# A change to a kernel

A Trainium2 kernel in raw Bass. Each change is traced through the code before it is run; then its result is given, and at the end why.

## The inputs

From the reference program:

~~~python
kernel_name = 'mk_flamingo_gated_d1_seqx_r4_635fb9'
~~~

The reference program's inputs, by name, type and shape:

~~~text
x: float32 [32, 128, 512]
ctx_512: float32 [32, 128, 128]
g_xattn: float32 [1]
g_ffn: float32 [1]
L0_xattn_Wq: float32 [2048, 512]
L0_xattn_w_kc_q: float32 [16, 128, 384]
L0_xattn_w_kc_kv: float32 [16, 128, 128]
L0_xattn_W_qr: float32 [16, 384, 64]
L0_xattn_W_kr: float32 [16, 128, 64]
L0_xattn_Wo: float32 [512, 2048]
L0_ffn_router: float32 [512, 8]
L0_ffn_w_up_gate: float32 [8, 512, 704]
L0_ffn_w_down: float32 [8, 352, 512]
L0_ffn_shared_w_up_gate: float32 [512, 2816]
L0_ffn_shared_w_down: float32 [1408, 512]
~~~

## The kernel

This version passes the check below. Parts that the changes do not touch are left out, as marked.

~~~python
from contextlib import ExitStack
import concourse.bass as bass
from concourse import mybir
F32 = mybir.dt.float32
BF16 = mybir.dt.bfloat16
I32 = mybir.dt.int32
ALU = mybir.AluOpType
ACT = mybir.ActivationFunctionType
AX = mybir.AxisListType
P = 128
NB = 32
S = 128
D = 512
KT = D // P
H = 16
R = 64
DQ = 384
NPAIR = H // 2
UPB = 4
NU = NB * UPB
NG = NB // 2
EPS = 1e-5
RSQRT_SEED = float(0x5F3759DF)
RSQRT_OPS = 17
E = 8
I = 352
CAP = 1280
J = 1408
JT = J // P
SLICE = KT * 2 * P + D
PIECE = SLICE // 2
IT = 3
IW = [P, P, I - 2 * P]
XW = KT * 2 * I + IT * D
XPIECE = XW // 4
TPX = CAP // P
NQ = E * TPX // 2
HI, LO = 0, 1
PASSES = ((HI, HI), (HI, LO), (LO, HI))
FIRST_STEP, LOOP_STEP, LOOPS, LAST_STEP = -24, 16, 5, 135
FFN_FIRST = 98
BODY = 16
def build(nc, x, kv_t, kv_n, gates, Wq, w_qk, W_qr, W_kr, w_kv, Wo_t, router, tables, ident, w_shared, w_expert,
          route_const, token_ids, out):
    ctx = ExitStack()
    with ctx:
        def sem(name):
            return ctx.enter_context(nc.semaphore(name))
        def bank(name):
            return ctx.enter_context(nc.psum_tensor(name, [P, 512], F32))
        ARENA = 52900
        arena = ctx.enter_context(nc.sbuf_tensor("arena", [P, ARENA], F32))
        taken = [0]
        def words(n):
            at = taken[0]
            taken[0] += n
            assert taken[0] <= ARENA, taken[0]
            return arena[:, at:at + n]
        def halves(region):
            return region.bitcast(BF16)
        ident_sb = words(P)
        table_sb = words(4 * P)
        router_sb = words(KT * E)
        gate_sb = words(2)
        tanh_sb = words(2)
        route_sb = words(2 * P + E)
        token_sb = words(NB).bitcast(I32)
        one, waited = words(1), words(16)
        zero_ids = words(E * CAP // P).bitcast(I32)
        logits = words(NB * E).rearrange("p (b e) -> p b e", e=E)
        slot_of = words(2 * NB).bitcast(I32).rearrange("p (b c) -> p b c", c=2)
        scatter_to = words(2 * NB).bitcast(I32).rearrange("p (b c) -> p b c", c=2)
        weight_of = words(2 * NB).rearrange("p (b c) -> p b c", c=2)
        bm_at = taken[0]
        B_region = words(2 * KT * H * R // 2)
        B_w = halves(B_region).rearrange("p (l t n) -> p l t n", l=2, t=KT)
        M_region = words(2 * H * D // 2)
        M_w = halves(M_region).rearrange("p (l h n) -> p l h n", l=2, h=H)
        BM_region = arena[:, bm_at:taken[0]]
        k_region = words(2 * NPAIR * 512)
        work_at = taken[0]
        Kr_w = halves(words(H * R)).rearrange("p (l n) -> p l n", l=2)
        q_region = words(2 * NPAIR * 256)
        qT = [halves(q_region[:, g * 2048:(g + 1) * 2048]).rearrange("p (l m n) -> p l m n", l=2, m=NPAIR)
              for g in range(2)]
        kblk = [halves(k_region[:, g * 4096:(g + 1) * 4096]).rearrange("p (l m b n) -> p l m b n", l=2, m=NPAIR, b=2)
                for g in range(2)]
        xT1_region = words(2 * KT * 256)
        xT1 = [halves(xT1_region[:, g * 1024:(g + 1) * 1024]).rearrange("p (l t n) -> p l t n", l=2, t=KT)
               for g in range(2)]
        kvT_region = words(2 * 256)
        kvT = [halves(kvT_region[:, g * 256:(g + 1) * 256]).rearrange("p (l n) -> p l n", l=2) for g in range(2)]
        kvN_region = words(2 * 256)
        kvN = [halves(kvN_region[:, g * 256:(g + 1) * 256]).rearrange("p (l b n) -> p l b n", l=2, b=2)
               for g in range(2)]
        kvT_raw = words(512).rearrange("p (r n) -> p r n", r=2)
        kvN_raw = words(256).rearrange("p (b n) -> p b n", b=2)
        rope_a = words(256)
        rope_b = words(256)
        prob_region = words(4 * 512)
        prob = prob_region.rearrange("p (u h n) -> p u h n", u=4, h=4)
        kr_at = taken[0]
        pT_region = words(512)
        pT = halves(pT_region).rearrange("p (l n) -> p l n", l=2)
        cT_region = words(512)
        cT = halves(cT_region).rearrange("p (l h n) -> p l h n", l=2, h=4)
        neg_max = words(16).rearrange("p (u h) -> p u h", u=4)
        den = words(16).rearrange("p (u h) -> p u h", u=4)
        rden = words(16).rearrange("p (u h) -> p u h", u=4)
        x_ln = words(2 * D).rearrange("p (b n) -> p b n", b=2)
        xn1 = words(2 * D).rearrange("p (b n) -> p b n", b=2)
        x1 = words(2 * D).rearrange("p (b n) -> p b n", b=2)
        factor_at = taken[0]
        xn2 = words(2 * D).rearrange("p (b n) -> p b n", b=2)
        xT32 = words(2 * D).rearrange("p (b n) -> p b n", b=2)
        xT2 = [halves(words(D)).rearrange("p (l t n) -> p l t n", l=2, t=KT) for _ in range(2)]
        stats = words(4 * 6).rearrange("p (c n) -> p c n", c=4)
        mean = words(4)
        mean_dif = words(4)
        var_eps = words(4)
        shifted = words(4)
        rstd = words(4)
        newton = words(4)
        work_region = arena[:, work_at:taken[0]]
        stage = words(2 * H * (D // 2 + 32))
        wqk_sb = stage[:, 0:3 * H * P].rearrange("p (t h k) -> p t h k", t=3, h=H)
        wqr_sb = stage[:, 3 * H * P:3 * H * (P + R)].rearrange("p (t h r) -> p t h r", t=3, h=H)
        Wq_sb = M_region.rearrange("p (h d) -> p h d", h=H)
        A_w = halves(prob_region[:, 0:H * R]).rearrange("p (l h r) -> p l h r", l=2, h=H)
        Wq_w = [halves(r).rearrange("p (l h d) -> p l h d", l=2, h=H // 2) for r in (k_region[:, 4096:], stage[:, 0:4096])]
        assert pT_region.shape == cT_region.shape
        kr_stage = arena[:, kr_at:kr_at + H * R]
        wo_wkv = words(4 * (D + P))
        mf_ring = wo_wkv.rearrange("p (s n) -> p s n", s=4)
        assert factor_at + 4 * (D + P) <= taken[0]
        mf_w = halves(arena[:, factor_at:factor_at + 4 * (D + P)]).rearrange("p (s l n) -> p s l n", s=4, l=2)
        wsh_raw = wo_wkv[:, 0:3 * PIECE].rearrange("p (s n) -> p s n", s=3)
        wsh = [halves(stage[:, i * SLICE:(i + 1) * SLICE]).rearrange("p (l n) -> p l n", l=2) for i in range(6)]
        wsh += [halves(k_region[:, i * SLICE:(i + 1) * SLICE]).rearrange("p (l n) -> p l n", l=2) for i in range(5)]
        wx = [halves(BM_region[:, i * XW:(i + 1) * XW]).rearrange("p (l n) -> p l n", l=2) for i in range(2)]
        spare = [BM_region[:, 2 * XW:], work_region]
        used = [0, 0]
        def reuse(n, r=1):
            at = used[r]
            used[r] += n
            assert used[r] <= spare[r].shape[1], (used, spare[r].shape)
            return spare[r][:, at:at + n]
# ... lines 148 to 172 left out
        score_bank = [bank("score0"), bank("score1")]
        t_bank = bank("t_bank")
        c_bank = bank("c_bank")
# ... lines 176 to 179 left out
        def piece_bank(q):
            return score_bank[1] if q % 2 == 1 and q < 8 else p_bank
# ... lines 182 to 187 left out
        x1_d = nc.dram_tensor("x1_d", [NB, S, D], F32, kind="Internal").ap()
        xn2_d = nc.dram_tensor("xn2_d", [NB, S, D], F32, kind="Internal").ap()
        xT2_d = nc.dram_tensor("xT2_d", [NB, P, 2 * D], BF16, kind="Internal").ap()
        y_d = nc.dram_tensor("y_d", [8, S, D], F32, kind="Internal").ap()
        slot_token_d = nc.dram_tensor("slot_token_d", [E * CAP, 1], I32, kind="Internal").ap()
        xrow_d = nc.dram_tensor("xrow_d", [E * CAP, D], F32, kind="Internal").ap()
# ... lines 194 to 200 left out
        wq_hi, wq_lo = sem("wq_hi"), [sem("wq_lo_even"), sem("wq_lo_odd")]
        mf_hi, mf_lo = sem("mf_hi"), sem("mf_lo")
        m_mm, m_hi, m_lo = sem("m_mm"), sem("m_hi"), sem("m_lo")
        tanh_done, kblk_zero = sem("tanh_done"), sem("kblk_zero")
        xln_in, kvt_in, kvn_in = sem("xln_in"), sem("kvt_in"), sem("kvn_in")
        xres_in = [sem("xres_in0"), sem("xres_in1")]
        x1_out = [sem("x1_out0"), sem("x1_out1")]
        xn2_out = [sem("xn2_out0"), sem("xn2_out1")]
        xT2_out = [sem("xT2_out0"), sem("xT2_out1")]
        scored, maxed, exped, inverted, normed = (sem("scored"), sem("maxed"), sem("exped"), sem("inverted"),
                                                  sem("normed"))
        pt_mm, pt_hi, pt_lo = sem("pt_mm"), sem("pt_hi"), sem("pt_lo")
        ct_mm, ct_hi, ct_lo = sem("ct_mm"), sem("ct_hi"), sem("ct_lo")
        o_mm, x1_done = sem("o_mm"), sem("x1_done")
        pr_mm, pr_hi, pr_lo = sem("pr_mm"), sem("pr_hi"), sem("pr_lo")
        ln_mm = {"l1": sem("l1_mm"), "l2": sem("l2_mm")}
        ln_up = {"l1": sem("l1_up"), "l2": sem("l2_up")}
        ln_lo = {"l1": sem("l1_lo"), "l2": sem("l2_lo")}
        lg_mm, lg_up = sem("lg_mm"), sem("lg_up")
        stat1, stat2 = sem("stat1"), sem("stat2")
        rsqrt_step, xn1_ready, xn2_ready = sem("rsqrt_step"), sem("xn1_ready"), sem("xn2_ready")
# ... lines 222 to 230 left out
        zeroed, ids_zero, scattered = sem("zeroed"), sem("ids_zero"), sem("scattered")
# ... lines 232 to 241 left out
        def wait(eng, s, c, per, it):
            if it is None:
                if c > 0:
                    eng.wait_ge(s, c)
            else:
                assert c > 0
                eng.wait_ge(s, it * per + c)
        def at(c, per, it):
            return c if it is None else it * per + c
        def run_steps(eng, step, last=LAST_STEP):
            for k in range(-12, LOOP_STEP):
                step(k, None)
            with eng.Fori(0, LOOPS) as it:
                for k in range(LOOP_STEP, LOOP_STEP + BODY):
                    step(k, it)
            for k in range(LOOP_STEP + BODY * LOOPS, last + 1):
                step(k, None)
        def within(i, n):
            return 0 <= i < n
        def run_shared(eng, step):
            for v in range(22, 33):
                step(v, None)
            with eng.Fori(0, 2) as it:
                for v in range(33, 55):
                    step(v, it)
            for v in range(77, 89):
                step(v, None)
        def run_experts(eng, step, first=-1):
            for k in range(first, 3):
                step(k, None)
            with eng.Fori(0, 3) as it:
                for k in range(3, 13):
                    step(k, it)
            for k in range(33, NQ + 1):
                step(k, None)
        def attention_over(eng):
            for s, c in ((o_mm, NB), (x1_done, NB), (lg_mm, NB), (lg_up, NB), (xn2_ready, NB), (ln_lo["l2"], NB),
                         (ropeN_step, 6 * NG)):
                eng.wait_ge(s, c)
            for p in range(2):
                for s in (x1_out, xn2_out, xT2_out):
                    eng.wait_ge(s[p], 16 * NB // 2)
        @block.sync
        def _(sp):
            def step(k, it):
                m = k % 8
                if m == 1:
                    g = (k + 23) // 8
                    if within(g, NG):
                        wait(sp, ropeT_step, 5 * g, 10, it)
                        sp.dma_start(kvT_raw, kv_t[at(g, 2, it)]).then_inc(kvt_in, 16)
                if m == 5:
                    g = (k + 11) // 8
                    if within(g, NG):
                        wait(sp, ropeN_step, 6 * g, 12, it)
                        sp.dma_start(kvN_raw, kv_n[at(g, 2, it)]).then_inc(kvn_in, 16)
                if k % 4 == 0 and within(k // 4 - 1, NB):
                    b = k // 4 - 1
                    wait(sp, x1_done, b + 1, 4, it)
                    sp.dma_start(x1_d[at(b, 4, it)], x1[:, b % 2, :]).then_inc(x1_out[b % 2], 16)
                if m == 2:
                    g = (k + 22) // 8
                    if within(g, NG):
                        wait(sp, xn1_ready, 2 * g, 4, it)
                        sp.dma_start(x_ln, x_g[at(g, 2, it)]).then_inc(xln_in, 16)
                    g = k // 8 - 1
                    for b in (2 * g, 2 * g + 1):
                        if within(b, NB):
                            wait(sp, xn2_ready, b + 1, 4, it)
                            sp.dma_start(xn2_d[at(b, 4, it)], xn2[:, b % 2, :]).then_inc(xn2_out[b % 2], 16)
                    for b in (2 * g + 2, 2 * g + 3):
                        if within(b, NB):
                            wait(sp, x1_out[b % 2], 16 * (b // 2), 32, it)
                            wait(sp, xn2_ready, b - 1, 4, it)
                            sp.dma_start(x1[:, b % 2, :], x[at(b, 4, it)]).then_inc(xres_in[b % 2], 16)
                if m in (6, 7):
                    b = 2 * (k // 8 - 1) + m - 6
                    if within(b, NB):
                        wait(sp, ln_lo["l2"], b + 1, 4, it)
                        sp.dma_start(xT2_d[at(b, 4, it)],
                                     xT2[b % 2].rearrange("p l t n -> p (l t n)")).then_inc(xT2_out[b % 2], 16)
                if -12 <= k < -8:
                    load_m(2 * (k + 12) + 8)
                    load_m(2 * (k + 12) + 9)
                if it is None and within(k - FFN_FIRST + 1, 12):
                    load_wsh(k - FFN_FIRST + 1)
            x_g = x.rearrange("(g b) s d -> g s b d", b=2)
            wo_h = Wo_t.rearrange("(h k) n -> h k n", h=H)
            def load_m(h):
                wait(sp, mf_lo, h - 3, 0, None)
                sp.dma_start(mf_ring[:, h % 4, 0:D], wo_h[h]).then_inc(wo_in[h % 4], 16)
                sp.dma_start(mf_ring[:, h % 4, D:], w_kv[h]).then_inc(wo_in[h % 4], 16)
            def load_wsh(n):
                sp.wait_ge(m_mm, H)
                wait(sp, wsh_lo, n - 2, 0, None)
                sp.dma_start(wsh_raw[:, n % 3, :], w_shared[n // 2, :, (n % 2) * PIECE:(n % 2 + 1) * PIECE])\
                    .then_inc(wsh_in[n % 3], 16)
            def load_wx(n, it):
                wait(sp, wx_lo, n - 1, 8, it)
                sp.dma_start(wx_raw[:, n % 2, :], w_x[at(n // 4, 2, it), n % 4]).then_inc(wx_in[n % 2], 16)
# ... lines 342 to 344 left out
            def load_a(c):
                heads = slice(4 * c, 4 * c + 4)
                sp.dma_start(wqk_sb[:, :, heads, :].rearrange("p t h k -> p t (h k)"), w_qk4[c]).then_inc(wa_in[c], 16)
                sp.dma_start(wqr_sb[:, :, heads, :].rearrange("p t h r -> p t (h r)"), W_qr4[c]).then_inc(wa_in[c], 16)
# ... lines 349 to 351 left out
            step(-23, None)
            sp.dma_start(ident_sb, ident).then_inc(table_in, 16)
            sp.dma_start(table_sb, tables).then_inc(table_in, 16)
            load_a(2)
# ... lines 356 to 370 left out
            sp.wait_ge(zeroed, 2)
            sp.dma_start(slot_token_d.rearrange("(p c) o -> p (c o)", p=P), zero_ids).then_inc(ids_zero, 16)
            xT2_g = xT2_d.rearrange("(g b) p n -> g p b n", b=4)
            for h in range(4, 8):
                load_m(h)
            run_steps(sp, step, NU - 2)
            sp.wait_ge(scored, NU)
            sp.dma_start(xs[0], xT2_g[0]).then_inc(xs_in[0], 16)
            for k in range(NU - 1, LAST_STEP + 1):
# ... lines 380 to 396 left out
            def load_ids(e, it):
                wait(sp, xt_mm, 5 * (e - 1), 10, it)
                sp.dma_start(ids[:, e % 2, :], ids_e[at(e, 2, it)]).then_inc(ids_in[e % 2], 16)
# ... lines 400 to 441 left out
            def store_out(t, c, it):
                wait(sp, comb_2, c + 1, 8, it)
                sp.dma_start(out[at(t, 8, it)], y_sb[:, t % 4, :]).then_inc(y_out, 16)
# ... lines 445 to 450 left out
        def _(pe):
            def step(k, it):
# ... lines 453 to 463 left out
                        for a, w in PASSES:
                            mm = pe.matmul(o_bank[b % 2][:, :], lhsT=cT[:, a, h, :], rhs=M_w[:, w, 4 * hg + h, :],
                                           start=(hg == 0 and n == 0), stop=(hg == 3 and n == 11))
                            n += 1
                    if hg == 3:
                        mm.then_inc(o_mm, 1)
                u = k + 1
                if within(u, NU):
                    g, b = u // 8, u // 4
                    wait(pe, pt_lo, u + 1, 16, it)
                    wait(pe, ct_lo, u, 16, it)
                    if u % 8 == 0:
                        wait(pe, ropeN_step, 6 * (g + 1), 12, it)
                    for n, (a, w) in enumerate(PASSES):
                        mm = pe.matmul(c_bank[:, :], lhsT=kvN[g % 2][:, a, b % 2, :], rhs=pT[:, w, :],
                                       start=(n == 0), stop=(n == 2))
                    mm.then_inc(ct_mm, 1)
                u = k + 2
                if within(u, NU):
                    wait(pe, normed, u + 1, 16, it)
                    wait(pe, pt_lo, u, 16, it)
                    for h in range(4):
                        mm = pe.transpose(t_bank[:, h * S:(h + 1) * S], prob[:, u % 4, h, :], ident_sb)
                    mm.then_inc(pt_mm, 1)
                u = k + 4
                if within(u, NU):
                    g, b, hg = u // 8, u // 4, u % 4
                    wait(pe, exped, u - 1, 16, it)
                    wait(pe, pr_lo, 8 * g + 2 * hg + 2, 16, it)
                    for pr in range(2):
                        mp = 2 * hg + pr
                        for n, (a, w) in enumerate(PASSES):
                            mm = pe.matmul(score_bank[u % 2][:, pr * 256:(pr + 1) * 256],
                                           lhsT=qT[g % 2][:, a, mp, (b % 2) * S:(b % 2 + 1) * S],
                                           rhs=kblk[g % 2][:, w, mp, b % 2, :], start=(n == 0), stop=(n == 2))
                    mm.then_inc(scored, 1)
                q = k + 12
                if within(q, 8 * NG):
# ... lines 502 to 529 left out
            def misc_free(t1, b, bl, it):
                for s, c, top in ((ln_lo["l1"], t1, NB), (ln_up["l2"], b, NB), (lg_up, bl, NB)):
                    wait(pe, s, min(c, top) if it is None else c, 4, it)
            def misc(k, it):
                m = k % 8
# ... lines 535 to 556 left out
            def ln_transposes(rows, done):
                for t in range(KT):
                    mm = pe.transpose(m_bank[:, t * P:(t + 1) * P], rows[:, t * P:(t + 1) * P], ident_sb)
                mm.then_inc(done, 1)
            def fuse_m(h):
                pe.wait_ge(mf_lo, h + 1)
                if h < 2:
                    pe.wait_ge(b_lo, 5 + h)
                else:
                    pe.wait_ge(m_lo, h - 1)
                for n, (a, w) in enumerate(PASSES):
                    mm = pe.matmul(o_bank[h % 2][:, :], lhsT=mf_w[:, h % 4, a, D:], rhs=mf_w[:, h % 4, w, 0:D],
                                   start=(n == 0), stop=(n == 2))
                mm.then_inc(m_mm, 1)
# ... lines 571 to 708 left out
            def shared_step(v, it):
                if 22 < v < 88:
                    gate_up(v, it)
                if v > 22:
                    down(v - 1, it)
            run_shared(pe, shared_step)
        @block.scalar
        def _(act):
            def step(k, it):
                m = k % 8
                u = k + 1
                if within(u, NU):
                    wait(act, ct_mm, u + 1, 16, it)
                    act.copy(cT[:, HI].rearrange("p h n -> p (h n)"), c_bank[:, :]).then_inc(ct_hi, 1)
                u = k + 2
                if within(u, NU):
                    wait(act, pt_mm, u + 1, 16, it)
                    act.copy(pT[:, HI, :], t_bank[:, :]).then_inc(pt_hi, 1)
                if k % 2 == 1:
                    upper_piece(k + 12, it)
                u = k + 4
                if within(u, NU):
                    wait(act, maxed, u + 1, 16, it)
                    for h in range(4):
                        mm = act.activation(prob[:, u % 4, h, :], score_bank[u % 2][:, h * S:(h + 1) * S], ACT.Exp,
                                            bias=neg_max[:, u % 4, h:h + 1], accum_out=den[:, u % 4, h:h + 1])
                    mm.then_inc(exped, 1)
                if k % 2 == 0:
                    upper_piece(k + 12, it)
                if -12 <= k < -4:
                    for h in (2 * (k + 12), 2 * (k + 12) + 1):
                        act.wait_ge(m_mm, h + 1)
                        act.copy(M_w[:, HI, h, :], o_bank[h % 2][:, :]).then_inc(m_hi, 1)
                    for h in (2 * (k + 12) + 4, 2 * (k + 12) + 5):
                        if h < H:
                            upper_mf(h)
                c = k // 8
                if m in (2, 3):
                    t1 = 2 * (c + 2) + m - 2
                    if within(t1, NB):
                        g = t1 // 2
                        wait(act, ln_mm["l1"], t1 + 1, 4, it)
                        act.copy(xT1[g % 2][:, HI, :, (t1 % 2) * S:(t1 % 2 + 1) * S],
                                 m_bank[:, :].rearrange("p (t n) -> p t n", t=KT)).then_inc(ln_up["l1"], 1)
                if m in (4, 5):
                    b = 2 * (c - 1) + m - 4
                    if within(b, NB):
                        wait(act, ln_mm["l2"], b + 1, 4, it)
                        wait(act, ln_lo["l2"], b - 1, 4, it)
                        wait(act, xT2_out[b % 2], 16 * (b // 2), 32, it)
                        act.copy(xT32[:, b % 2, :], m_bank[:, :])
                        act.copy(xT2[b % 2][:, HI].rearrange("p t n -> p (t n)"),
                                 m_bank[:, :]).then_inc(ln_up["l2"], 1)
                if m in (6, 7):
                    b = 2 * (c - 1) + m - 6
                    if within(b, NB):
                        wait(act, lg_mm, b + 1, 4, it)
                        act.copy(logits[:, b, :] if it is None else logits[:, bass.ds(at(b, 4, it), 1), :],
                                 m_bank[:, 0:E] if it is None else
                                 m_bank[:, 0:E].rearrange("p (o e) -> p o e", o=1)).then_inc(lg_up, 1)
                if it is None and within(k - FFN_FIRST, 12):
                    split_wsh(k - FFN_FIRST)
            def upper_mf(h):
                act.wait_ge(wo_in[h % 4], 32 * (h // 4 + 1))
                wait(act, m_mm, h - 3, 0, None)
                act.copy(mf_w[:, h % 4, HI, :], mf_ring[:, h % 4, :]).then_inc(mf_hi, 1)
            def upper_piece(q, it):
                if within(q, 8 * NG):
                    wait(act, pr_mm, q + 1, 16, it)
                    g, j = q // 8, q % 8
                    jp = slice(2 * (j // 2), 2 * (j // 2) + 2)
                    src = piece_bank(q)
                    if j % 2 == 0:
                        act.copy(qT[g % 2][:, HI, jp, :],
                                 src[:, :].rearrange("p (m n) -> p m n", m=2)).then_inc(pr_hi, 1)
                    else:
                        if q in (1, 9):
                            act.wait_ge(kblk_zero, 1 + q // 9)
                        for s in range(2):
                            i = act.copy(kblk[g % 2][s * R:(s + 1) * R, HI, jp, :, s * S:(s + 1) * S],
                                         src[s * R:(s + 1) * R, :].rearrange("p (m b n) -> p m b n", m=2, b=2))
                        i.then_inc(pr_hi, 1)
            def split_wsh(n):
                act.wait_ge(wsh_in[n % 3], 16 * (n // 3 + 1))
                act.copy(wsh[n // 2][:, HI, (n % 2) * PIECE:(n % 2 + 1) * PIECE], wsh_raw[:, n % 3, :])\
                    .then_inc(wsh_hi, 1)
            def split_wx(n, it):
                e, r = n // 4, n % 4
                wait(act, wx_in[n % 2], 16 * (n // 2 + 1), 64, it)
                if r == 0:
                    wait(act, xd_mm, 10 * (e - 1), 20, it)
                act.copy(wx[e % 2][:, HI, r * XPIECE:(r + 1) * XPIECE], wx_raw[:, n % 2, :]).then_inc(wx_hi, 1)
            def upper_a(half):
                act.wait_ge(a_mm, half + 1)
                act.copy(A_w[:, HI, 8 * half:8 * half + 8, :].rearrange("p h r -> p (h r)"),
                         ab_bank[half][:, :]).then_inc(a_hi, 1)
            def upper_wq(h):
                if h % 4 == 0:
                    act.wait_ge(wq_in[h // 4], 16)
                act.copy(Wq_w[h // 8][:, HI, h % 8, :], Wq_sb[:, h, :]).then_inc(wq_hi, 1)
            def upper_b(n):
                act.wait_ge(b_mm, n + 1)
                act.copy(B_w[:, HI, n % KT, (n // KT) * 512:(n // KT + 1) * 512],
                         ab_bank[(n + 2) % 4][:, :]).then_inc(b_hi, 1)
# ... lines 813 to 824 left out
            act.wait_ge(kr_in, 16)
            act.copy(Kr_w[:, HI, :], kr_stage).then_inc(kr_hi, 1)
            act.wait_ge(const_in, 64)
            act.activation(tanh_sb, gate_sb, ACT.Tanh).then_inc(tanh_done, 1)
            for n in range(4, 8):
                upper_b(n)
            def silu_step(v, it):
                wait(act, gu_mm, v + 1, 22, it)
                act.activation(silu[v % 2], gate_bank[v % 2][:, :], ACT.Silu).then_inc(silu_done, 1)
            run_steps(act, step, NU + 3)
            silu_step(0, None)
            for k in range(NU + 4, LAST_STEP + 1):
                step(k, None)
            silu_step(1, None)
            attention_over(act)
            for v in range(1, 22):
                if v == 4:
                    act.wait_ge(ranked, 1)
                    act.copy(rt_rank, gate_bank[0][:, 0:N8])
                    act.copy(rt_count, gate_bank[0][:, N8:2 * N8]).then_inc(rank_up, 1)
                if v > 1:
                    silu_step(v, None)
# ... lines 847 to 849 left out
                if v == 3:
                    act.wait_ge(gap_done, 1)
                    act.activation(rt_exp, rt_gap, ACT.Exp).then_inc(exp_done, 1)
                if 16 <= v < 20:
                    split_wx(v - 16, None)
# ... lines 855 to 874 left out
            def row_out(n1, it):
                wait(act, xd_mm, n1 + 1, 20, it)
                wait(act, xo_out[n1 % 4], 16 * (n1 // 4), 80, it)
                act.copy(xo[:, n1 % 4, :], xd_bank[n1 % 2][:, :]).then_inc(xo_up, 1)
            expert_step(-1, None)
            silu_step(22, None)
            run_experts(act, expert_step, 0)
            def shared_step(v, it):
                if 22 < v < 88:
                    silu_step(v, it)
            run_shared(act, shared_step)
        @block.vector
        def _(dve):
            def lower(dst, src, hi):
                return dve.tensor_tensor(dst, src, hi, ALU.subtract)
            def step(k, it):
# ... lines 891 to 893 left out
                def links(*which):
                    if m in (0, 1) and (within(g2, NG) or within(g1, NG)):
                        for i in which:
                            rsqrt_link(i, g2, g1, it)
                u = k + 3
                if within(u, NU):
                    wait(dve, exped, u + 1, 16, it)
                    dve.reciprocal(rden[:, u % 4, :], den[:, u % 4, :]).then_inc(inverted, 1)
                links(*((1, 2) if m == 0 else (10, 11)))
                if k % 4 == 3 and within(k // 4, NB):
# ... lines 904 to 907 left out
                        dve.wait_ge(tanh_done, 1)
                    dve.scalar_tensor_tensor(out=x1[:, b % 2, :], in0=o_bank[b % 2][:, :], scalar=tanh_sb[:, 0:1],
                                             in1=x1[:, b % 2, :], op0=ALU.mult, op1=ALU.add).then_inc(x1_done, 1)
                u = k + 1
                if within(u, NU):
                    wait(dve, ct_hi, u + 1, 16, it)
                    lower(cT[:, LO].rearrange("p h n -> p (h n)"), c_bank[:, :],
                          cT[:, HI].rearrange("p h n -> p (h n)")).then_inc(ct_lo, 1)
                links(*((3, 4) if m == 0 else (12, 13)))
                u = k + 2
                if within(u, NU):
                    wait(dve, pt_hi, u + 1, 16, it)
                    lower(pT[:, LO, :], t_bank[:, :], pT[:, HI, :]).then_inc(pt_lo, 1)
                links(*((5,) if m == 0 else (14,)))
                u = k + 4
                if within(u, NU):
                    wait(dve, scored, u + 1, 16, it)
                    dve.tensor_reduce(neg_max[:, u % 4, :], score_bank[u % 2][:, :].rearrange("p (h n) -> p h n", h=4),
                                      AX.X, ALU.max, negate=True).then_inc(maxed, 1)
                links(*((6, 7) if m == 0 else (15, 16)))
                q = k + 12
                if within(q, 8 * NG):
# ... lines 930 to 953 left out
                if -12 <= k < -4:
                    for h in (2 * (k + 12), 2 * (k + 12) + 1):
                        dve.wait_ge(m_hi, h + 1)
                        lower(M_w[:, LO, h, :], o_bank[h % 2][:, :], M_w[:, HI, h, :]).then_inc(m_lo, 1)
                if k % 4 == 3 and within(k // 4, NB):
                    b = k // 4
# ... lines 960 to 1003 left out
            def norms(g2, g1, it):
                if within(g2, NG) or within(g1, NG):
                    wait(dve, rsqrt_step, RSQRT_OPS * (g1 + 1), 2 * RSQRT_OPS, it)
                if within(g1, NG):
                    for s in range(2):
                        wait(dve, ln_mm["l1"], 2 * g1 + s - 1, 4, it)
                        dve.tensor_scalar(xn1[:, s, :], x_ln[:, s, :], mean[:, 2 + s:3 + s],
                                          rstd[:, 2 + s:3 + s], ALU.subtract, ALU.mult).then_inc(xn1_ready, 1)
                if within(g2, NG):
                    for s in range(2):
# ... lines 1014 to 1016 left out
                        dve.tensor_scalar(xn2[:, s, :], x1[:, s, :], mean[:, s:s + 1], rstd[:, s:s + 1],
                                          ALU.subtract, ALU.mult).then_inc(xn2_ready, 1)
            def lower_a(half):
                dve.wait_ge(a_hi, half + 1)
                lower(A_w[:, LO, 8 * half:8 * half + 8, :].rearrange("p h r -> p (h r)"), ab_bank[half][:, :],
                      A_w[:, HI, 8 * half:8 * half + 8, :].rearrange("p h r -> p (h r)")).then_inc(a_lo, 1)
            def lower_wq(h):
                dve.wait_ge(wq_hi, h + 1)
                lower(Wq_w[h // 8][:, LO, h % 8, :], Wq_sb[:, h, :], Wq_w[h // 8][:, HI, h % 8, :])\
                    .then_inc(wq_lo[0], 1)
            def lower_b(n):
                dve.wait_ge(b_hi, n + 1)
                cols = slice((n // KT) * 512, (n // KT + 1) * 512)
                lower(B_w[:, LO, n % KT, cols], ab_bank[(n + 2) % 4][:, :], B_w[:, HI, n % KT, cols]).then_inc(b_lo, 1)
            for k in range(FIRST_STEP, -14):
                step(k, None)
# ... lines 1033 to 1041 left out
            dve.wait_ge(kr_hi, 1)
            lower(Kr_w[:, LO, :], kr_stage, Kr_w[:, HI, :]).then_inc(kr_lo, 1)
            for n in range(4, 8):
                lower_b(n)
            run_steps(dve, step)
            def hidden(v, it):
                wait(dve, silu_done, v + 1, 22, it)
                dve.tensor_tensor(h32[v % 2], silu[v % 2], up_bank[v % 2][:, :], ALU.mult).then_inc(h_mul, 1)
                wait(dve, h_mul, v + 1, 22, it)
                dve.tensor_copy(hsh[v % 2][:, HI, :], h32[v % 2]).then_inc(h_hi, 1)
                wait(dve, h_hi, v + 1, 22, it)
                lower(hsh[v % 2][:, LO, :], h32[v % 2], hsh[v % 2][:, HI, :]).then_inc(h_lo, 1)
            def add_shared(g, it):
                if g < 7:
                    wait(dve, acc_mm, g + 1, 2, it)
                wait(dve, y_in, 16 * (g + 1 if it is None and g < 2 else g + 3), 32, it)
                for t in range(4):
                    if g == 7:
                        dve.wait_ge(comb_2, 28 + t + 1)
                        dve.wait_ge(acc_mm, 8 + t)
                    dve.scalar_tensor_tensor(out=y_sb[:, t, :], in0=acc_bank[t][:, :], scalar=tanh_sb[:, 1:2],
                                             in1=y_sb[:, t, :], op0=ALU.mult, op1=ALU.add).then_inc(y_done, 1)
# ... lines 1064 to 1077 left out
            def link(ins):
                links[0] += 1
                ins.then_inc(route_step, 1)
                dve.wait_ge(route_step, links[0])
            def tiles(v):
                return v.unsqueeze(2).broadcast_to([P, NB, E])
            def per(v):
                return v.rearrange("p (b e) -> p b e", e=E)
            def choose():
# ... lines 1087 to 1098 left out
                dve.tensor_tensor(mask32, rt_hot[:, 0, :], rt_hot[:, 1, :], ALU.add).then_inc(masked, 1)
                dve.tensor_tensor(rt_gap, rt_top[:, 1, :], rt_top[:, 0, :], ALU.subtract).then_inc(gap_done, 1)
                dve.memset(rt_sum[:, 0, 0:P], 0.0)
                link(dve.memset(rt_sum[:, 1, 0:P], 0.0))
            def place():
# ... lines 1104 to 1114 left out
                link(dve.tensor_tensor(rt_share[:, 1, :], rt_share[:, 0, :], rt_exp, ALU.mult))
            def slots(c):
                link(dve.tensor_tensor(rt_a, rt_hot[:, c, :], rt_b, ALU.mult))
                link(dve.tensor_reduce(rt_pos, per(rt_a), AX.X, ALU.add))
# ... lines 1119 to 1126 left out
                link(dve.tensor_scalar(rt_c, rt_share[:, c, :], tanh_sb[:, 1:2], None, ALU.mult))
                dve.tensor_tensor(weight_of[:, :, c], rt_c, rt_valid, ALU.mult).then_inc(routed, 1)
                dve.wait_ge(routed, c + 1)
            hidden(0, None)
            hidden(1, None)
            def lower_wsh(n):
                dve.wait_ge(wsh_hi, n + 1)
                cols = slice((n % 2) * PIECE, (n % 2 + 1) * PIECE)
                lower(wsh[n // 2][:, LO, cols], wsh_raw[:, n % 3, :], wsh[n // 2][:, HI, cols]).then_inc(wsh_lo, 1)
            attention_over(dve)
            lower_wsh(12)
# ... lines 1138 to 1178 left out
            def shared_step(v, it):
                g, m = v // JT, v % JT
                if 22 < v < 88:
                    hidden(v, it)
                if m == 0 and g > 2:
                    add_shared(g - 1, it)
                if v >= 84 and v < 88:
                    add_experts(28 + v - 84, None)
                if 24 <= v < 32:
                    add_experts(v - 24, None)
                if v >= 34 and 1 <= m <= 4:
                    add_experts(4 * (g - 1) + m - 1, it)
            run_shared(dve, shared_step)
        @block.gpsimd
        def _(pool):
            tab = table_sb.rearrange("p (i n) -> p i n", i=4)
            def both(t):
                return tab[:, t, :].unsqueeze(1).broadcast_to([P, 2, P])
            def step(k, it):
                m = k % 8
                c = k // 8
                if -12 <= k < -6:
                    lower_mf(2 * (k + 12) + 4)
                    lower_mf(2 * (k + 12) + 5)
                if k == -6:
                    pool.wait_ge(b_mm, 4)
                    pool.memset(k_region[:, 4096:8192], 0.0).then_inc(kblk_zero, 1)
                u = k + 3
                if within(u, NU):
                    wait(pool, inverted, u + 1, 16, it)
                    pool.tensor_tensor(prob[:, u % 4], prob[:, u % 4],
                                       rden[:, u % 4, :].unsqueeze(2).broadcast_to([P, 4, S]),
                                       ALU.mult).then_inc(normed, 1)
                if m in (4, 5):
                    b = 2 * (c - 1) + m - 4
                    if within(b, NB):
                        wait(pool, ln_up["l2"], b + 1, 4, it)
                        pool.tensor_tensor(xT2[b % 2][:, LO].rearrange("p t n -> p (t n)"), xT32[:, b % 2, :],
                                           xT2[b % 2][:, HI].rearrange("p t n -> p (t n)"),
                                           ALU.subtract).then_inc(ln_lo["l2"], 1)
                if m == 0 and within(c + 2, NG):
                    g = c + 2
                    raw = kvT_raw.rearrange("p r (b n) -> p r b n", b=2)
                    a, b = (r.rearrange("p (b n) -> p b n", b=2) for r in (rope_a, rope_b))
                    base = 5 * g
                    def link(ins, i):
                        ins.then_inc(ropeT_step, 1)
                        wait(pool, ropeT_step, base + i, 10, it)
                    wait(pool, kvt_in, 16 * (g + 1), 32, it)
                    wait(pool, pr_mm, 8 * (g - 1), 16, it)
                    wait(pool, ropeN_step, max(6 * (g - 3) + 6, 0), 12, it)
                    link(pool.tensor_tensor(a, raw[:, 0], both(0), ALU.mult), 1)
                    link(pool.tensor_tensor(b, raw[:, 1], both(1), ALU.mult), 2)
                    link(pool.tensor_tensor(kvT[g % 2][:, HI, :], rope_a, rope_b, ALU.add), 3)
                    link(pool.tensor_tensor(a, a, b, ALU.add), 4)
                    link(pool.tensor_tensor(kvT[g % 2][:, LO, :], rope_a, kvT[g % 2][:, HI, :], ALU.subtract), 5)
                if m == 4 and within((k + 4) // 8, NG):
                    g = (k + 4) // 8
                    a, b = (r.rearrange("p (b n) -> p b n", b=2) for r in (rope_a, rope_b))
                    base = 6 * g
                    def link(ins, i):
                        ins.then_inc(ropeN_step, 1)
                        wait(pool, ropeN_step, base + i, 12, it)
                    wait(pool, kvn_in, 16 * (g + 1), 32, it)
                    wait(pool, ct_mm, 8 * (g - 1), 16, it)
                    hf = P // 2
                    link(pool.tensor_tensor(a, kvN_raw, both(2), ALU.mult), 1)
                    link(pool.tensor_tensor(b[:, :, 0:hf], kvN_raw[:, :, hf:P],
                                            tab[:, 3, 0:hf].unsqueeze(1).broadcast_to([P, 2, hf]), ALU.mult), 2)
                    link(pool.tensor_tensor(b[:, :, hf:P], kvN_raw[:, :, 0:hf],
                                            tab[:, 3, hf:P].unsqueeze(1).broadcast_to([P, 2, hf]), ALU.mult), 3)
                    link(pool.tensor_tensor(kvN[g % 2][:, HI], a, b, ALU.add), 4)
                    link(pool.tensor_tensor(a, a, b, ALU.add), 5)
                    link(pool.tensor_tensor(kvN[g % 2][:, LO], a, kvN[g % 2][:, HI], ALU.subtract), 6)
                if it is None and within(k - FFN_FIRST, 12):
                    lower_wsh(k - FFN_FIRST)
            def lower_mf(h):
                pool.wait_ge(mf_hi, h + 1)
                pool.tensor_tensor(mf_w[:, h % 4, LO, :], mf_ring[:, h % 4, :], mf_w[:, h % 4, HI, :],
                                   ALU.subtract).then_inc(mf_lo, 1)
            def lower_wsh(n):
                pool.wait_ge(wsh_hi, n + 1)
                cols = slice((n % 2) * PIECE, (n % 2 + 1) * PIECE)
                pool.tensor_tensor(wsh[n // 2][:, LO, cols], wsh_raw[:, n % 3, :], wsh[n // 2][:, HI, cols],
                                   ALU.subtract).then_inc(wsh_lo, 1)
            pool.memset(zero_ids, 0).then_inc(zeroed, 1)
            pool.memset(one, 1.0).then_inc(zeroed, 1)
            pool.memset(k_region[:, 0:4096], 0.0).then_inc(kblk_zero, 1)
# ... lines 1267 to 1270 left out
            for h in range(1, H, 2):
                pool.wait_ge(wq_hi, h + 1)
                pool.tensor_tensor(Wq_w[h // 8][:, LO, h % 8, :], Wq_sb[:, h, :], Wq_w[h // 8][:, HI, h % 8, :],
                                   ALU.subtract).then_inc(wq_lo[1], 1)
            for h in range(4):
                lower_mf(h)
            pool.wait_ge(const_in, 64)
            run_steps(pool, step)
            def wait_first(s, c, per, it, i):
                wait(pool, s, c, per, it)
                if it is not None:
                    pool.tensor_tensor(waited[:, i:i + 1], one, one, ALU.add)
            attention_over(pool)
            pool.wait_ge(routed, 2)
            pool.wait_ge(ids_zero, 16)
            for b in range(NB):
                for c in range(2):
# ... lines 1288 to 1291 left out
            def lower_wx(n, it):
                e, cols = n // 4, slice((n % 4) * XPIECE, (n % 4 + 1) * XPIECE)
                wait(pool, wx_hi, n + 1, 8, it)
                pool.tensor_tensor(wx[e % 2][:, LO, cols], wx_raw[:, n % 2, :], wx[e % 2][:, HI, cols],
                                   ALU.subtract).then_inc(wx_lo, 1)
            for n in range(4):
                lower_wx(n, None)
            xn2_rows = xn2_d.rearrange("b s d -> (b s) d")
            def gather(q, it):
                e = q // 5
                if q % 5 == 0:
                    wait_first(ids_in[e % 2], 16 * (e // 2 + 1), 16, it, 10 + e % 2)
                wait_first(xt_mm, q - 1, 10, it, q % 10)
                for b in range(2):
                    i = 2 * (q % 5) + b
                    pool.indirect_dma_start(
                        out=xg[q % 2][:, b, :], out_offset=None, in_=xn2_rows,
                        in_offset=bass.IndirectOffsetOnAxis(ap=ids[:, e % 2, i:i + 1], axis=0))\
                        .then_inc(xg_in[q % 2], 16)
            def expert_step(k, it):
                if k == -1:
                    gather(0, None)
                e = (k + 4) // 5
                if 1 <= e < E and (k + 4) % 5 < 4:
                    lower_wx(4 * e + (k + 4) % 5, it)
                if within(k + 2, NQ):
                    gather(k + 2, it)
            run_experts(pool, expert_step)
            def gather_rows(s, it):
                wait_first(comb_2, 4 * s, 8, it, 12 + s % 2)
                cols = at(4 * s, 8, it)
                src = lambda v: (v[:, cols:cols + 4, :] if it is None else v[:, bass.ds(cols, 4), :])
                pool.tensor_copy(weight_now.rearrange("p (b c) -> p b c", c=2), src(weight_of))
                pool.tensor_copy(slot_now.rearrange("p (b c) -> p b c", c=2), src(slot_of)).then_inc(now_done, 1)
                wait_first(now_done, s + 1, 2, it, 14 + s % 2)
                for i in range(8):
                    pool.indirect_dma_start(out=r_sb[:, i, :], out_offset=None, in_=xrow_d,
                                            in_offset=bass.IndirectOffsetOnAxis(ap=slot_now[:, i:i + 1], axis=0))\
                        .then_inc(r_in, 16)
            def shared_step(v, it):
                g, m = v // JT, v % JT
                if v in (22, 28):
                    gather_rows(0 if v == 22 else 1, None)
                if v == 32:
                    gather_rows(2, None)
                if v >= 34 and m == 5 and g < 8:
                    gather_rows(g, it)
# ... lines 1339 to 1343 left out
def kernel(**inputs):
# ... lines 1345 to 1383 left out
    args = [nc.dram_tensor(k, a.shape, mybir.dt.from_np(a.dtype), kind="ExternalInput").ap()
            for k, a in arrays.items()]
    out = nc.dram_tensor("result", (NB, S, D), F32, kind="ExternalOutput").ap()
# ... lines 1387 to 1390 left out
~~~

## The check

Each version is built for the chip and then run in the instruction-level simulator with its race detector on. The run must end, and the outputs must be finite and agree with the reference within bounds. A version can fail by a data race, a semaphore race, a deadlock, NaN or inf, wrong values, a read of memory that it has not written, or a refusal by the build. The simulator fills memory that was never written with NaN and refuses most reads of bytes that still belong to an earlier tile.

## Change 1, to the kernel above

~~~diff
--- before.py
+++ after.py
@@ -48,12 +48,12 @@
             return ctx.enter_context(nc.semaphore(name))
         def bank(name):
             return ctx.enter_context(nc.psum_tensor(name, [P, 512], F32))
-        ARENA = 52900
+        ARENA = 53200
         arena = ctx.enter_context(nc.sbuf_tensor("arena", [P, ARENA], F32))
         taken = [0]
         def words(n):
             at = taken[0]
-            taken[0] += n
+            taken[0] += (n + 7) // 8 * 8
             assert taken[0] <= ARENA, taken[0]
             return arena[:, at:at + n]
         def halves(region):
@@ -66,11 +66,7 @@
         route_sb = words(2 * P + E)
         token_sb = words(NB).bitcast(I32)
         one, waited = words(1), words(16)
-        zero_ids = words(E * CAP // P).bitcast(I32)
         logits = words(NB * E).rearrange("p (b e) -> p b e", e=E)
-        slot_of = words(2 * NB).bitcast(I32).rearrange("p (b c) -> p b c", c=2)
-        scatter_to = words(2 * NB).bitcast(I32).rearrange("p (b c) -> p b c", c=2)
-        weight_of = words(2 * NB).rearrange("p (b c) -> p b c", c=2)
         bm_at = taken[0]
         B_region = words(2 * KT * H * R // 2)
         B_w = halves(B_region).rearrange("p (l t n) -> p l t n", l=2, t=KT)
@@ -97,11 +93,13 @@
         kvN_raw = words(256).rearrange("p (b n) -> p b n", b=2)
         rope_a = words(256)
         rope_b = words(256)
-        prob_region = words(4 * 512)
-        prob = prob_region.rearrange("p (u h n) -> p u h n", u=4, h=4)
+        prob_region = words(2 * 512)
+        prob = prob_region.rearrange("p (u h n) -> p u h n", u=2, h=4)
+        share = [halves(words(512)).rearrange("p (l h n) -> p l h n", l=2, h=4) for _ in range(2)]
+        pT = [halves(words(512)).rearrange("p (l n) -> p l n", l=2)]
         kr_at = taken[0]
         pT_region = words(512)
-        pT = halves(pT_region).rearrange("p (l n) -> p l n", l=2)
+        pT.append(halves(pT_region).rearrange("p (l n) -> p l n", l=2))
         cT_region = words(512)
         cT = halves(cT_region).rearrange("p (l h n) -> p l h n", l=2, h=4)
         neg_max = words(16).rearrange("p (u h) -> p u h", u=4)
@@ -112,7 +110,9 @@
         x1 = words(2 * D).rearrange("p (b n) -> p b n", b=2)
         factor_at = taken[0]
         xn2 = words(2 * D).rearrange("p (b n) -> p b n", b=2)
-        xT32 = words(2 * D).rearrange("p (b n) -> p b n", b=2)
+        xT32_region = words(2 * D)
+        xT32 = xT32_region.rearrange("p (b n) -> p b n", b=2)
+        zero_ids = xT32_region[:, 2 * D - E * CAP // P:].bitcast(I32)
         xT2 = [halves(words(D)).rearrange("p (l t n) -> p l t n", l=2, t=KT) for _ in range(2)]
         stats = words(4 * 6).rearrange("p (c n) -> p c n", c=4)
         mean = words(4)
@@ -132,6 +132,8 @@
         kr_stage = arena[:, kr_at:kr_at + H * R]
         wo_wkv = words(4 * (D + P))
         mf_ring = wo_wkv.rearrange("p (s n) -> p s n", s=4)
+        slots = wo_wkv[:, 3 * PIECE:3 * PIECE + 6 * NB].rearrange("p (k b c) -> p k b c", k=3, c=2)
+        slot_of, scatter_to, weight_of = slots[:, 0].bitcast(I32), slots[:, 1].bitcast(I32), slots[:, 2]
         assert factor_at + 4 * (D + P) <= taken[0]
         mf_w = halves(arena[:, factor_at:factor_at + 4 * (D + P)]).rearrange("p (s l n) -> p s l n", s=4, l=2)
         wsh_raw = wo_wkv[:, 0:3 * PIECE].rearrange("p (s n) -> p s n", s=3)
@@ -207,9 +209,9 @@
         x1_out = [sem("x1_out0"), sem("x1_out1")]
         xn2_out = [sem("xn2_out0"), sem("xn2_out1")]
         xT2_out = [sem("xT2_out0"), sem("xT2_out1")]
-        scored, maxed, exped, inverted, normed = (sem("scored"), sem("maxed"), sem("exped"), sem("inverted"),
-                                                  sem("normed"))
-        pt_mm, pt_hi, pt_lo = sem("pt_mm"), sem("pt_hi"), sem("pt_lo")
+        scored, maxed, exped, inverted = sem("scored"), sem("maxed"), sem("exped"), sem("inverted")
+        share_hi, share_lo = sem("share_hi"), sem("share_lo")
+        pt_in, turn_begun = [sem("pt_in0"), sem("pt_in1")], sem("turn_begun")
         ct_mm, ct_hi, ct_lo = sem("ct_mm"), sem("ct_hi"), sem("ct_lo")
         o_mm, x1_done = sem("o_mm"), sem("x1_done")
         pr_mm, pr_hi, pr_lo = sem("pr_mm"), sem("pr_hi"), sem("pr_lo")
@@ -285,6 +287,13 @@
         def _(sp):
             def step(k, it):
                 m = k % 8
+                u = k + 3
+                if within(u, NU):
+                    wait(sp, share_lo, u + 1, 16, it)
+                    if it is not None:
+                        sp.sem_inc(turn_begun, 1)
+                    sp.dma_start_transpose(pT[u % 2].rearrange("p l (h n) -> p (l h) n", h=4),
+                                           share[u % 2].rearrange("p l h n -> p (l h n)")).then_inc(pt_in[u % 2], 16)
                 if m == 1:
                     g = (k + 23) // 8
                     if within(g, NG):
@@ -470,21 +479,14 @@
                 u = k + 1
                 if within(u, NU):
                     g, b = u // 8, u // 4
-                    wait(pe, pt_lo, u + 1, 16, it)
+                    wait(pe, pt_in[u % 2], 16 * (u // 2 + 1), 128, it)
                     wait(pe, ct_lo, u, 16, it)
                     if u % 8 == 0:
                         wait(pe, ropeN_step, 6 * (g + 1), 12, it)
                     for n, (a, w) in enumerate(PASSES):
-                        mm = pe.matmul(c_bank[:, :], lhsT=kvN[g % 2][:, a, b % 2, :], rhs=pT[:, w, :],
+                        mm = pe.matmul(c_bank[:, :], lhsT=kvN[g % 2][:, a, b % 2, :], rhs=pT[u % 2][:, w, :],
                                        start=(n == 0), stop=(n == 2))
                     mm.then_inc(ct_mm, 1)
-                u = k + 2
-                if within(u, NU):
-                    wait(pe, normed, u + 1, 16, it)
-                    wait(pe, pt_lo, u, 16, it)
-                    for h in range(4):
-                        mm = pe.transpose(t_bank[:, h * S:(h + 1) * S], prob[:, u % 4, h, :], ident_sb)
-                    mm.then_inc(pt_mm, 1)
                 u = k + 4
                 if within(u, NU):
                     g, b, hg = u // 8, u // 4, u % 4
@@ -720,17 +722,14 @@
                 if within(u, NU):
                     wait(act, ct_mm, u + 1, 16, it)
                     act.copy(cT[:, HI].rearrange("p h n -> p (h n)"), c_bank[:, :]).then_inc(ct_hi, 1)
-                u = k + 2
-                if within(u, NU):
-                    wait(act, pt_mm, u + 1, 16, it)
-                    act.copy(pT[:, HI, :], t_bank[:, :]).then_inc(pt_hi, 1)
                 if k % 2 == 1:
                     upper_piece(k + 12, it)
                 u = k + 4
                 if within(u, NU):
                     wait(act, maxed, u + 1, 16, it)
+                    wait(act, share_lo, u - 1, 16, it)
                     for h in range(4):
-                        mm = act.activation(prob[:, u % 4, h, :], score_bank[u % 2][:, h * S:(h + 1) * S], ACT.Exp,
+                        mm = act.activation(prob[:, u % 2, h, :], score_bank[u % 2][:, h * S:(h + 1) * S], ACT.Exp,
                                             bias=neg_max[:, u % 4, h:h + 1], accum_out=den[:, u % 4, h:h + 1])
                     mm.then_inc(exped, 1)
                 if k % 2 == 0:
@@ -914,10 +913,14 @@
                     lower(cT[:, LO].rearrange("p h n -> p (h n)"), c_bank[:, :],
                           cT[:, HI].rearrange("p h n -> p (h n)")).then_inc(ct_lo, 1)
                 links(*((3, 4) if m == 0 else (12, 13)))
-                u = k + 2
+                u = k + 3
                 if within(u, NU):
-                    wait(dve, pt_hi, u + 1, 16, it)
-                    lower(pT[:, LO, :], t_bank[:, :], pT[:, HI, :]).then_inc(pt_lo, 1)
+                    wait(dve, share_hi, u + 1, 16, it)
+                    for h in range(4):
+                        i = dve.scalar_tensor_tensor(out=share[u % 2][:, LO, h, :], in0=prob[:, u % 2, h, :],
+                                                     scalar=rden[:, u % 4, h:h + 1], in1=share[u % 2][:, HI, h, :],
+                                                     op0=ALU.mult, op1=ALU.subtract)
+                    i.then_inc(share_lo, 1)
                 links(*((5,) if m == 0 else (14,)))
                 u = k + 4
                 if within(u, NU):
@@ -1206,9 +1209,10 @@
                 u = k + 3
                 if within(u, NU):
                     wait(pool, inverted, u + 1, 16, it)
-                    pool.tensor_tensor(prob[:, u % 4], prob[:, u % 4],
+                    wait(pool, pt_in[u % 2], 16 * (u // 2), 128, it)
+                    pool.tensor_tensor(share[u % 2][:, HI], prob[:, u % 2],
                                        rden[:, u % 4, :].unsqueeze(2).broadcast_to([P, 4, S]),
-                                       ALU.mult).then_inc(normed, 1)
+                                       ALU.mult).then_inc(share_hi, 1)
                 if m in (4, 5):
                     b = 2 * (c - 1) + m - 4
                     if within(b, NB):
~~~

### Trace

1. The hunks, in order.
- ARENA goes to 53200, and `words` rounds each region up to 8 words.
- `zero_ids`, `slot_of`, `scatter_to` and `weight_of` lose their own regions.
- `prob` shrinks to 2 slots. `share` (2 slots, bf16 hi/lo) and a second `pT` are new.
- `zero_ids` becomes the last 80 words of `xT32_region`.
- `slots` takes 192 words of `wo_wkv` after `3 * PIECE`.
- `normed`, `pt_mm`, `pt_hi` and `pt_lo` go. `share_hi`, `share_lo`, `pt_in[2]` and `turn_begun` come.
- SP gains a DMA transpose of `share[u % 2]` into `pT[u % 2]`.
- PE drops its transposes into `t_bank`, and its c matmul waits on `pt_in`.
- ACT drops the pT copy, and its Exp waits on `share_lo`.
- DVE forms the low half of `share`, and Pool the high half.

2. Space. Up to `logits`: 128+512+32+8+8+264+32+8+16+256 = 1264. B 4096 and M 8192 give 13552, and `k_region` 8192 gives 21744. Kr, q, xT1, kvT, kvN, the raws and rope add 9472, giving 31216. Prob 1024, share 1024, pT 512+512 and cT 512 give 34800. The three 16s give 34848. x_ln, xn1 and x1 give 37920 = `factor_at`. xn2, xT32 and xT2 give 40992. stats 24 and six times 8 give 41064. stage 9216 gives 50280, and wo_wkv 2560 gives 52840. That is 211360 bytes. The arena is 212800 bytes, against about 208 KiB usable. It fits as far as printed lines show; lines 148 to 172 are left out.

3. Transpose operands. The Trainium skill's DMA page asks for HWDGE, a 2-byte dtype, an SBUF destination, a partition count in multiples of 16 and 32-byte alignment. SP issues it, the data is bf16, there are 128 partitions, and 8-word rounding gives 32-byte starts. Input [128, 1024] has column `(l h n)`, and the output is [n, (l h), p]. So `pT[n, l, h*128+p] = share[p, l, h, n]`, which is the layout the c matmul wants. No other transposing DMA is in the diff.

4. Is `share` overwritten early? For u=0,1 Pool's count is 0 and the wait is skipped. For u=2 it waits `pt_in[0]` >= 16, so transpose 0 has landed. In the loop at k=16, u=19: 128*it + 144 on `pt_in[1]`, the completions of u=1,3,..,17, nine of them. That matches. At u=127 (k=124): 16*63 = 1008, the odd units through 125. DVE's low half of u-2 precedes that transpose through `share_lo`.

5. Is `pT` overwritten while PE reads it? SP waits `share_lo` >= u+1. DVE reaches that after `wait(dve, ct_hi, u + 1...)` for unit u-2 in the same step. ACT raises that only after `ct_mm` of u-2, the matmul which reads `pT[u % 2]`. At u=2 the chain is `ct_hi` >= 1, `ct_mm` >= 1. Ordered. PE's read of `pT` needs 16*(u//2+1): u=0 gives 16, u=127 gives 1024, both exact. Transpose u+2 is issued only after Pool saw transpose u complete, so no two DMAs share one `pt_in` in flight.

6. `prob` with two slots. ACT writes unit u after `share_lo` >= u-1, so DVE has read u-2, and Pool's `share_hi` came before that. `rden` written by DVE and read by DVE as a scalar could be stale, since the vector page says the DRAIN does not protect this. The route `inverted` -> Pool -> `share_hi` -> DVE wait closes it.

7. Does SP now close a cycle? Transpose k+3 in SP step k must follow SP's step k-1 waits. At k=8c+7 SP waits `ln_lo["l2"]`, raised by Pool at step 8c+5. Pool there needs `pt_in` of unit 8c+6, issued at SP step 8c+3. At k=8c+5 SP waits `ropeN_step` 6(c+2), raised by Pool step 8c+4, which needs unit 8c+5 from SP step 8c+2. At k%4==0 `x1_done` comes from DVE step k-1, which needs unit k from SP step k-3. All point backward. `turn_begun` has no waiter.

8. `slots`: 3*768 = 2304, +192 = 2496, inside 2560. `wsh_raw` ends at 2304. `mf_ring` slot 3 (1920..2560) overlaps, but its last use precedes `m_mm` 16, long before routing. The routing writers are partly left out. Nothing printed conflicts.

9. `A_w` uses `prob_region[:, 0:1024]`, exactly the new size. `kr_stage` at `kr_at` covers pT_region and cT_region, 1024 words. The first `pT` lies outside it.

10. `zero_ids` in `xT32_region`. Relative to `factor_at`: xT32 is 1024..2048, so `zero_ids` is 1968..2048. `mf_w` is laid over `factor_at` for 2560 words, 640 per slot. Slot 3 is 1920..2560, its HI half 1920..2240. So `zero_ids` lies wholly within `mf_w[:, 3, HI, :]`. Does anything hold ACT's `upper_mf(3)` until the DMA has read the zeros?

11. The reader is `sp.dma_start(slot_token_d..., zero_ids).then_inc(ids_zero, 16)`. The only printed wait on `ids_zero` is Pool's, after `attention_over(pool)`. The writer `upper_mf(3)` waits `wo_in[3]` >= 32 and `m_mm` >= 0, the latter skipped. `wo_in[3]` is raised by `load_m(3)`. After the zeros' DMA, SP issues `load_m` for 4..7 and then 8 upward, so load 3 is not after it in SP's printed program. Its completion says nothing of the zeros' DMA.

12. Could a later chain hold it? `load_m(4)` needs `mf_lo` >= 1, and `load_m(7)` needs `mf_lo` >= 4, meaning Pool's `lower_mf(3)`, which itself follows `upper_mf(3)`. So these come after the write. The ACT lines calling `upper_mf(0..3)` are left out, but the diff does not alter them, and earlier `zero_ids` had its own bytes. In printed lines the DMA read and the ACT write are unordered. If the write comes first, weight bits also become token ids in DRAM, but the conflict itself is the first thing met.

13. Weighing. The transpose pipeline holds: space, alignment, counts and slot reuse all close. The unclosed place is the aliasing of `zero_ids` with `mf_w` slot 3 HI, during setup, before any attention unit. The forecast is a data race between SP's DMA read of `zero_ids` and ACT's copy into `mf_w[:, 3, HI, :]`. Doubt remains only for an ordering hidden in the left-out setup lines.

Verdict before the run: it fails with a data race (chance of passing: 27 in 100).

### Result

The version failed with a data race.

~~~text
RaceCondition: Single-core race (core 0)
WRITE(arena) without proper synchronization with prior op READ(arena) that updates ids_zero to 16, but this WRITE only waited on ids_zero >= 0. The prior op is SDMA packets on HWDGE queue of SP (qSPDynamicHW) engines 0,1,2,3,4,5,6,7,8,9,10,11,12,13,14,15 (#31 on engine 0).
Prior Instruction I-86 :  SP DMACopy wait:S[zeroed]>=2 out=[dt.int32@slot_token_d_set:[[80, 128], [1, 80]]] in=[dt.int32@arena_set+39888:[[53200, 128], [1, 80]]] queue=qSPDynamicHW mode=Copy oob_is_err=True cce_op=AluOpType.bypass single_packet=False ant_dge_precooked=True  update:S[ids_zero]+=16
Current Instruction I-9647 : ACT TensorCopy wait:S[wo_in3]>=32 out=[dt.bfloat16@arena_set+79680:[[106400, 128], [1, 640]]] in=[dt.float32@arena_set+52200:[[53200, 128], [1, 640]]]  update:S[mf_hi]++1
~~~

## Trying a fix

Steps 10 to 12 found it: I-86 is SP's `ids_zero` DMA reading `zero_ids` at word 39888; I-9647 is ACT's `upper_mf(3)`, waiting only on `wo_in3`. Moving the zeros past `mf_w` needs one Pool wait and keeps weight setup independent of SP's left-out setup order.

~~~diff
--- before.py
+++ after.py
@@ -113,6 +113,6 @@
         xT32_region = words(2 * D)
         xT32 = xT32_region.rearrange("p (b n) -> p b n", b=2)
-        zero_ids = xT32_region[:, 2 * D - E * CAP // P:].bitcast(I32)
         xT2 = [halves(words(D)).rearrange("p (l t n) -> p l t n", l=2, t=KT) for _ in range(2)]
+        zero_ids = arena[:, taken[0] - E * CAP // P:taken[0]].bitcast(I32)
         stats = words(4 * 6).rearrange("p (c n) -> p c n", c=4)
         mean = words(4)
@@ -1280,4 +1280,5 @@
                 lower_mf(h)
             pool.wait_ge(const_in, 64)
+            pool.wait_ge(ids_zero, 16)
             run_steps(pool, step)
             def wait_first(s, c, per, it, i):
~~~

The zeros move to the last 80 words of `xT2[1]`, past the 2560 words of `mf_w`. Pool alone first writes those words, in the LO half at k=13, now after `ids_zero` >= 16. SP issues that DMA before its own `run_steps`, so a cycle is unlikely. No space is added. Left-out setup uses of that tail and a transpose fault hidden until now remain possible, so passing is likely but not certain. Chance of passing: 70 in 100.

The patched version passed the check.

The pass confirms that the two hunks together end the race; neither was tested alone, and the patched version was not run on a chip. They cure the fault and keep the rest of the change. "Keeps weight setup independent" is too wide: `lower_mf(4)` to `lower_mf(15)` stand in `run_steps`, behind the new wait. Given up is overlap of those early Pool steps with the zeros' DMA. Pool's `k == 13`, before `xT2[1]` is written, is another place for the wait.

## Why change 1 failed

The deciding rule is from the Trainium skill's DMA page: a DMA's data is settled only after its full completion increment, so an engine that overwrites the bytes it reads must be ordered after that increment, for example by its own wait or through a chain of waits, unless the full increment of a later DMA of the same queue, on the same SDMA engines, already shows that it has finished reading. Before the change, the ids had a region of their own, and no printed line reused it. A chip could be harmed: if ACT's write came first, weight bits would become token ids (not run).

The trace in hindsight. The forecast of a data race was right. Steps 10 to 12 decided it: the overlap, the skipped `m_mm` wait, and the finding that no load issued after the zeros' DMA orders the write.

One inference in step 12 is false as worded: it says that loads 4 to 7 all come after the write. `load_m(4)`, `load_m(5)` and `load_m(6)` need only `mf_lo` >= 1, 2 and 3, which do not require `upper_mf(3)`. Only `load_m(7)`, which needs `mf_lo` >= 4, must come after it. The conclusion stands, because `upper_mf(3)` waits on `wo_in[3]`, which loads 4 to 6 do not raise.

Steps 2, 8, 11 and 12 rested partly on left-out lines. The message settles the doubt left in step 13: no setup line orders this pair. The patched version passed with the transpose pipeline, the slots and the 53200-word arena unchanged, so the closings in steps 2 to 9 met no objection in the simulator. That settles nothing about a chip.

To carry over. When a buffer loses its own region and moves into one with aliases, compute the word ranges of every alias and check that each compute engine that writes an alias is ordered, by its own wait or through a chain of waits, after the full completion of any SP or ACT DMA that may still be reading the moved buffer.
